# A change to a kernel

A Trainium2 kernel in Tile. Each change is traced through the code before it is run; then its result is given, and at the end why.

## The inputs

The reference program's inputs, by name, type and shape:

~~~text
x: float32 [64, 32, 512]
cond_128: float32 [64, 128]
fside_S_0: float32 [32]
L0_cond_W0: float32 [128, 128]
L0_cond_b0: float32 [128]
L0_cond_W1: float32 [128, 128]
L0_cond_b1: float32 [128]
L0_cond_W2: float32 [128, 8]
L0_cond_b2: float32 [8]
L0_cond_weight: float32 [8, 32, 32, 1]
L0_cond_bias_k: float32 [8, 32]
L0_attn_in_proj_w: float32 [10304, 512]
L0_attn_conv_weight: float32 [6144, 4]
L0_attn_conv_bias: float32 [6144]
L0_attn_dt_bias: float32 [64]
L0_attn_A_log: float32 [64]
L0_attn_D: float32 [64]
L0_attn_norm_weight: float32 [4096]
L0_attn_out_proj_w: float32 [512, 4096]
L0_cond2_weight: float32 [32, 8, 9]
L0_cond2_c_weight: float32 [32, 128]
L0_ffn_weight: float32 [512, 512]
L0_ffn_bias: float32 [512]
L0_ffn_centroids: float32 [64, 512]
L0_ffn_assignments: int32 [512]
~~~

## The kernel

This version passes the check below.

~~~python
from contextlib import ExitStack
import concourse.bass as bass
import concourse.tile as tile
from concourse import mybir
from concourse._compat import with_exitstack
F32 = mybir.dt.float32
F32R = mybir.dt.float32r
BF16 = mybir.dt.bfloat16
AF = mybir.ActivationFunctionType
ALU = mybir.AluOpType
AX = mybir.AxisListType
PSUM = bass.MemoryType.PSUM
DRAM = bass.MemoryType.DRAM
P = 128
NB = 64
L = 32
DM = 512
NG = 8
HPG = 8
NT = 4
TOK = 512
NBG = 4
KC = 4
EPS = 1e-05
THRESHOLD = 0.01
INV_TEMPERATURE = 10.0
@with_exitstack
def mamba_block_kernel(
    ctx: ExitStack,
    tc: tile.TileContext,
    x_in, pack1, pack2, wk, win, wdt, wout, tw, wf, bf, cent, asg, cl_in, out,
):
    nc = tc.nc
    const = ctx.enter_context(tc.tile_pool(name="const", bufs=1))
    dram = ctx.enter_context(tc.tile_pool(name="dram", bufs=1, space=DRAM))
    x1_d = [dram.tile([16, L, DM], F32, tag=f"x1_{t}", name=f"x1_{t}") for t in range(NT)]
    wsp_d = [
        dram.tile([P, 2, KC, P], F32, tag=f"wsp_{n}", name=f"wsp_{n}") for n in range(10 * NG)
    ]
    wos_d = [dram.tile([P, 2, KC, DM], F32, tag=f"wos_{g}", name=f"wos_{g}") for g in range(NG)]
    da_d = [dram.tile([16, 64, L], F32, tag=f"da_{t}", name=f"da_{t}") for t in range(NT)]
    PACK1 = (("condT", NB), ("w0", P), ("w1", P), ("w2", 8), ("b2", 8), ("b0", 1), ("b1", 1))
    PACK2 = (
        ("ident", P), ("cw", P), ("convw", 192), ("convb", 48), ("dsk", 32), ("nw", 32),
        ("same", L), ("pick", 8), ("bk", L), ("dtb", 1), ("alog", 1), ("fs", 1),
    )
    def packed(ap, fields, name, eng):
        n = sum(f[1] for f in fields)
        t = const.tile([P, n], F32, tag=name, name=name)
        eng.dma_start(out=t, in_=ap)
        r, at = {}, 0
        for k, m in fields:
            r[k] = t[:, at : at + m]
            at += m
        return r
    k1 = packed(pack1, PACK1, "pack1", nc.sync)
    ones = const.tile([P, P], F32, tag="ones", name="ones")
    nc.vector.memset(ones, 1.0)
    warm = const.tile([P, 1], F32, tag="warm", name="warm")
    nc.scalar.activation(warm, ones[:, 0:1], AF.Gelu)
    mhalf = const.tile([P, NBG], F32, tag="mhalf", name="mhalf")
    nc.vector.memset(mhalf, -0.5)
    main = ExitStack()
    sb = main.enter_context(tc.tile_pool(name="sb", bufs=1))
    ps = main.enter_context(tc.tile_pool(name="ps", bufs=1, space=PSUM))
    quad = ps.tile([P, 4, TOK], F32, tag="quad", name="quad", bufs=1)
    turn = [0]
    def bank():
        turn[0] = (turn[0] + 1) % 4
        return quad[:, turn[0], :]
    abd = const.tile([P, NBG, P], F32, tag="abd", name="abd")
    nc.vector.memset(abd, 0.0)
    bbd = const.tile([P, NBG, P], F32, tag="bbd", name="bbd")
    nc.vector.memset(bbd, 0.0)
    wk_s = const.tile([P, L, 8], F32, tag="wk_s", name="wk_s")
    nc.sync.dma_start(out=wk_s, in_=wk)
    acc_of = {}
    def load_acc(T):
        acc = sb.tile([P, NBG, DM], F32, tag="acc", name=f"acc{T}", bufs=2)
        nc.sync.dma_start(
            out=acc,
            in_=x_in[16 * T : 16 * T + 16].rearrange("(g b) s d -> (b s) g d", g=NBG),
        )
        acc_of[T] = acc
    load_acc(0)
    k2 = packed(pack2, PACK2, "pack2", nc.sync)
    ident, same, bk_s = k2["ident"], k2["same"], k2["bk"]
    convw_s = k2["convw"].rearrange("p (c k) -> p c k", k=4)
    convb_s, dsk_s, nw_s, dtb_s = k2["convb"], k2["dsk"], k2["nw"], k2["dtb"]
    h1_ps = ps.tile([P, NB], F32, tag="gs", name="h1_ps", bufs=1)
    nc.tensor.matmul(h1_ps, lhsT=k1["w0"], rhs=k1["condT"], start=True, stop=True)
    h1 = const.tile([P, NB], F32, tag="h1", name="h1")
    nc.scalar.activation(h1, h1_ps, AF.Gelu, bias=k1["b0"])
    h2_ps = ps.tile([P, NB], F32, tag="gs", name="h2_ps", bufs=1)
    nc.tensor.matmul(h2_ps, lhsT=k1["w1"], rhs=h1, start=True, stop=True)
    h2 = const.tile([P, NB], F32, tag="h2", name="h2")
    nc.scalar.activation(h2, h2_ps, AF.Gelu, bias=k1["b1"])
    agg_of = {}
    def attend(T):
        h2r = sb.tile([P, 16, L], F32, tag="y", name=f"h2r{T}", bufs=3)
        nc.vector.tensor_copy(
            h2r, h2[:, 16 * T : 16 * T + 16].unsqueeze(2).to_broadcast([P, 16, L])
        )
        lg_ps = ps.tile([P, NBG, 8], F32, tag="gs", name=f"lg_ps{T}", bufs=1)
        for bg in range(NBG):
            nc.tensor.matmul(
                lg_ps[:, bg, :],
                lhsT=h2r[:, 4 * bg : 4 * bg + 4, :].rearrange("p b i -> p (b i)"),
                rhs=k1["w2"],
                start=True,
                stop=True,
            )
        full = [P, NBG, 8]
        lg = sb.tile(full, F32, tag="lg", name=f"lg{T}", bufs=1)
        nc.vector.tensor_tensor(lg, lg_ps, k1["b2"].unsqueeze(1).to_broadcast(full), ALU.add)
        mx = sb.tile([P, NBG], F32, tag="mx", name=f"mx{T}", bufs=2)
        nc.vector.tensor_reduce(mx, lg, AX.X, ALU.max)
        nc.vector.tensor_tensor(lg, lg, mx.unsqueeze(2).to_broadcast(full), ALU.subtract)
        att = sb.tile(full, F32, tag="att", name=f"att{T}", bufs=1)
        nc.scalar.activation(att, lg, AF.Exp)
        sm = sb.tile([P, NBG], F32, tag="sm", name=f"sm{T}", bufs=2)
        nc.vector.tensor_reduce(sm, att, AX.X, ALU.add)
        nc.vector.reciprocal(sm, sm)
        nc.vector.tensor_tensor(att, att, sm.unsqueeze(2).to_broadcast(full), ALU.mult)
        agg = sb.tile([P, NBG, L], F32, tag="agg", name=f"agg{T}", bufs=1)
        nc.vector.tensor_tensor(lg, att, k2["pick"].unsqueeze(1).to_broadcast(full), ALU.mult)
        asel = sb.tile([P, NBG], F32, tag="asel", name=f"asel{T}", bufs=1)
        nc.vector.tensor_reduce(asel, lg, AX.X, ALU.add)
        tmps = {}
        for bg in (3, 0, 1, 2):
            tmp = sb.tile([P, L, 8], F32, tag="aggt", name=f"aggt{T}_{bg}", bufs=2)
            (nc.gpsimd if bg == 3 else nc.vector).tensor_tensor(
                tmp, wk_s, att[:, bg, :].unsqueeze(1).to_broadcast([P, L, 8]), ALU.mult
            )
            tmps[bg] = tmp
            if bg < 3:
                nc.vector.tensor_reduce(agg[:, bg, :], tmp, AX.X, ALU.add)
        nc.vector.tensor_reduce(agg[:, 3, :], tmps[3], AX.X, ALU.add)
        for q in range(4):
            r = slice(32 * q, 32 * q + 32)
            nc.vector.tensor_copy(abd[r, :, r], agg[r])
            nc.gpsimd.tensor_tensor(
                bbd[r, :, r],
                asel[r].unsqueeze(2).to_broadcast([32, NBG, L]),
                bk_s[r, :].unsqueeze(1).to_broadcast([32, NBG, L]),
                ALU.mult,
            )
    def mm_split(o, a_hi, a_lo, b_hi, b_lo, n):
        last = 3 * n - 1
        j = 0
        for a, b in ((a_hi, b_hi), (a_lo, b_hi), (a_hi, b_lo)):
            for k in range(n):
                nc.tensor.matmul(o, lhsT=a(k), rhs=b(k), start=j == 0, stop=j == last)
                j += 1
    hid_of = {}
    def cond(T):
        acc = acc_of[T]
        hid = sb.tile([P, 2, KC, TOK], F32R, tag="hid", name=f"hid{T}", bufs=1)
        hid_hi, hid_lo = hid[:, 0], hid[:, 1]
        hid_of[T] = (hid_hi, hid_lo)
        h_of = []
        for k in range(KC):
            h_ps = ps.tile([P, TOK], F32, tag="mm", name=f"h_ps{T}_{k}", bufs=3)
            for bg in range(NBG):
                nc.tensor.matmul(
                    h_ps[:, 128 * bg : 128 * bg + 128],
                    lhsT=acc[:, bg, 128 * k : 128 * k + 128],
                    rhs=abd[:, bg, :],
                    start=True,
                    stop=True,
                )
            if k == 0:
                b_ps = bank()
                nc.tensor.matmul(
                    b_ps, lhsT=ones, rhs=bbd.rearrange("p g t -> p (g t)"), start=True, stop=True
                )
                cb_t = sb.tile([P, TOK], F32, tag="y", name=f"cb{T}", bufs=3)
                nc.scalar.copy(cb_t, b_ps)
            h_sb = sb.tile(
                [P, TOK], F32, tag=("y", "y2")[k // 2], name=f"h_sb{T}_{k}", bufs=3
            )
            nc.vector.tensor_tensor(
                h_sb.rearrange("p (q g t) -> p g q t", q=4, g=NBG),
                h_ps.rearrange("p (g q t) -> p g q t", q=4, g=NBG),
                cb_t.rearrange("p (g q t) -> p g q t", q=4, g=NBG),
                ALU.add,
            )
            nc.scalar.copy(hid_hi[:, k, :], h_sb)
            h_of.append(h_sb)
        for k in range(KC):
            nc.vector.tensor_tensor(
                hid_lo[:, k, :], h_of[k], hid_hi[:, k, :].bitcast(F32), ALU.subtract
            )
    ctxT = const.tile([P, NB], F32, tag="ctxT", name="ctxT")
    wdt_hi = const.tile([P, KC, P], F32R, tag="wdt_hi", name="wdt_hi")
    wdt_lo = const.tile([P, KC, P], F32R, tag="wdt_lo", name="wdt_lo")
    e1 = const.tile([P, 1], F32, tag="e1", name="e1")
    e2 = const.tile([P, 1], F32, tag="e2", name="e2")
    def setup_rest():
        wdt_s = sb.tile([P, KC, P], F32, tag="dt", name="wdt_s", bufs=1)
        nc.sync.dma_start(out=wdt_s, in_=wdt)
        nc.scalar.copy(wdt_hi, wdt_s)
        nc.vector.tensor_tensor(wdt_lo, wdt_s, wdt_hi.bitcast(F32), ALU.subtract)
        ac = const.tile([P, 2], F32, tag="ac", name="ac")
        nc.vector.tensor_scalar(ac[:, 0:1], k2["alog"], 88.0, None, ALU.min)
        nc.vector.tensor_scalar(ac[:, 1:2], k2["alog"], 88.0, 0.0, ALU.subtract, ALU.max)
        nc.vector.tensor_scalar(ac[:, 1:2], ac[:, 1:2], 80.0, None, ALU.min)
        nc.scalar.activation(e1, ac[:, 0:1], AF.Exp)
        nc.scalar.activation(e2, ac[:, 1:2], AF.Exp)
        ct_ps = ps.tile([P, NB], F32, tag="gs", name="ct_ps", bufs=1)
        nc.tensor.matmul(ct_ps, lhsT=k2["cw"], rhs=k1["condT"], start=True, stop=True)
        nc.vector.tensor_scalar(ctxT, ct_ps, k2["fs"], None, ALU.add)
    dtt_of = {}
    def dt_stage(T):
        hid_hi, hid_lo = hid_of[T]
        d_ps = ps.tile([P, TOK], F32, tag="mm", name=f"d_ps{T}", bufs=3)
        mm_split(
            d_ps,
            lambda k: wdt_hi[:, k, :],
            lambda k: wdt_lo[:, k, :],
            lambda k: hid_hi[:, k, :],
            lambda k: hid_lo[:, k, :],
            KC,
        )
        w = sb.tile([P, 5, 256], F32, tag="dt", name=f"dt{T}", bufs=1)
        v, e, s, q, m = (w[:, n] for n in range(5))
        dv = d_ps.rearrange("p (q f g t) -> p f g q t", q=4, f=2, g=2)
        for r, f in ((slice(0, 64), 0), (slice(64, 128), 1)):
            nc.vector.tensor_scalar(
                v[r].rearrange("p (g q t) -> p g q t", g=2, q=4), dv[r, f], dtb_s[r], None, ALU.add
            )
        nc.scalar.activation(e, v, AF.Abs)
        nc.scalar.activation(e, e, AF.Exp, scale=-1.0)
        nc.vector.tensor_scalar(s, e, 2.0, None, ALU.add)
        nc.vector.reciprocal(s, s)
        nc.vector.tensor_tensor(s, s, e, ALU.mult)
        nc.vector.tensor_tensor(e, s, s, ALU.mult)
        nc.vector.tensor_scalar(q, e, 1.0 / 15.0, None, ALU.mult)
        for c in (13.0, 11.0, 9.0, 7.0, 5.0, 3.0):
            nc.vector.scalar_tensor_tensor(q, q, 1.0 / c, e, ALU.add, ALU.mult)
        nc.vector.scalar_tensor_tensor(q, q, 1.0, s, ALU.add, ALU.mult)
        nc.vector.tensor_scalar(v, v, 0.0, None, ALU.max)
        nc.vector.scalar_tensor_tensor(v, q, 2.0, v, ALU.mult, ALU.add)
        nc.vector.tensor_scalar(m, v, e1, 1.0e4, ALU.mult, ALU.min)
        nc.vector.tensor_scalar(m, m, e2, 200.0, ALU.mult, ALU.min)
        nc.scalar.activation(m, m, AF.Exp, scale=-1.0)
        mv = m.rearrange("h (b t) -> h b t", t=L)
        nc.vector.memset(mv[:, :, 0:1], 0.0)
        for f in range(2):
            nc.sync.dma_start(
                out=da_d[T][8 * f : 8 * f + 8].rearrange("b h t -> h b t"),
                in_=mv[64 * f : 64 * f + 64],
            )
        t_ps = ps.tile([P, 2, 2, 64], F32, tag="gs", name=f"t_ps{T}", bufs=1)
        for k in range(2):
            nc.tensor.transpose(
                t_ps[:, k].rearrange("p f h -> p (f h)"), v[:, 128 * k : 128 * k + 128], ident
            )
        dtt = sb.tile([P, 2, 2, 64], F32, tag="dtt", name=f"dtt{T}", bufs=2)
        nc.scalar.copy(dtt, t_ps.rearrange("p k f h -> p f k h"))
        dtt_of[T] = dtt.rearrange("p f k h -> p (f k) h")
    ORDER = [("z", 0), ("x", 0), ("z", 1), ("x", 1), ("z", 2), ("x", 2),
             ("z", 3), ("x", 3), ("B", 0), ("C", 0)]
    def chunk_id(g, kind, c):
        if kind == "z":
            return 4 * g + c
        if kind == "x":
            return 32 + 4 * g + c
        return (64 if kind == "B" else 72) + g
    raws = {}
    splits = {}
    def w_tile(n):
        return sb.tile([P, 2, KC, P], F32R, tag="wsp", name=f"wsp{n}", bufs=6)
    def w_load(n):
        i, c = divmod(n, 10)
        if i >= NT * NG:
            return
        if i >= NG:
            w = w_tile(n)
            nc.sync.dma_start(out=w.bitcast(F32), in_=wsp_d[n % (10 * NG)])
            splits[n] = w
            return
        w = sb.tile([P, KC, P], F32, tag="raw", name=f"w{n}", bufs=4)
        nc.sync.dma_start(out=w, in_=win[chunk_id(i % NG, *ORDER[c])])
        raws[n] = w
    def w_split(n):
        if n >= NG * 10:
            return
        w = raws.pop(n)
        t = w_tile(n)
        nc.scalar.copy(t[:, 0], w)
        nc.gpsimd.tensor_tensor(t[:, 1], w, t[:, 0].bitcast(F32), ALU.subtract)
        splits[n] = t
    keep = []
    state = {}
    def chunk(i, c):
        n = 10 * i + c
        g = i % NG
        kind, k = ORDER[c]
        st = state[i]
        w_load(n + 5)
        w_split(n + 3)
        for m, t in keep:
            nc.sync.dma_start(out=wsp_d[m], in_=t.bitcast(F32))
        keep.clear()
        w2 = splits.pop(n)
        if i < NG:
            keep.append((n, w2))
        hi, lo = w2[:, 0], w2[:, 1]
        hid_hi, hid_lo = hid_of[i // NG]
        o = ps.tile([P, TOK], F32, tag="mm", name=f"mm{n}", bufs=3)
        mm_split(
            o,
            lambda q: hi[:, q, :],
            lambda q: lo[:, q, :],
            lambda q: hid_hi[:, q, :],
            lambda q: hid_lo[:, q, :],
            KC,
        )
        tag, bufs = {"B": ("B", 2), "C": ("C", 2), "x": ("x", 8), "z": ("z", 6)}[kind]
        t = sb.tile([P, TOK], F32, tag=tag, name=f"{kind}{n}", bufs=bufs)
        if kind == "z":
            nc.scalar.activation(t, o, AF.Silu)
        else:
            cc = chunk_id(g, kind, k) - 32
            nc.scalar.activation(
                t, o, AF.Identity, bias=convb_s[:, cc : cc + 1], scale=convw_s[:, cc, 3:4]
            )
            ov = o.rearrange("p (b t) -> p b t", t=L)
            tv = t.rearrange("p (b t) -> p b t", t=L)
            for d in (1, 2, 3):
                nc.vector.scalar_tensor_tensor(
                    tv[:, :, d:],
                    ov[:, :, : L - d],
                    convw_s[:, cc, 3 - d : 4 - d],
                    tv[:, :, d:],
                    ALU.mult,
                    ALU.add,
                )
            nc.scalar.activation(t, t, AF.Silu)
        if kind == "x":
            if k == 0:
                st["xs"] = sb.tile([P, 4, NBG, 4, L], F32, tag="xs", name=f"xs{i}", bufs=1)
            nc.vector.transpose(
                st["xs"][:, :, :, k].rearrange("p b g c -> p (b g) c"),
                t.rearrange("p (n t) -> p n t", t=L),
            )
        st[(kind, k)] = t
    def da_load(i):
        T, g = divmod(i, NG)
        da = sb.tile([P, NBG, HPG * L], F32, tag="da", name=f"da{i}", bufs=1)
        for q in range(4):
            src = da_d[T].rearrange("(g b) h t -> b g (h t)", b=4)[
                q, :, HPG * L * g : HPG * L * (g + 1)
            ]
            nc.sync.dma_start(
                out=da[32 * q : 32 * q + 32], in_=src.partition_broadcast(32)
            )
        state[i]["da"] = da
    def scan(i):
        T, g = divmod(i, NG)
        st = state[i]
        src = sb.tile([P, NBG, HPG, L], F32, tag="src", name=f"src{i}", bufs=1)
        for bg in range(NBG):
            nc.gpsimd.tensor_tensor(
                src[:, bg],
                dtt_of[T][:, bg, HPG * g : HPG * g + HPG].unsqueeze(2).to_broadcast([P, HPG, L]),
                same.unsqueeze(1).to_broadcast([P, HPG, L]),
                ALU.mult,
            )
        flat = src.rearrange("p g h t -> p (g h t)")
        nc.vector.tensor_tensor_scan(
            flat, st.pop("da").rearrange("p g x -> p (g x)"), flat, 0.0, ALU.mult, ALU.add
        )
        st["dec"] = src
    def gram(i):
        st = state[i]
        g_ps = ps.tile([P, NBG, L], F32, tag="gs", name=f"g_ps{i}", bufs=1)
        for bg in range(NBG):
            for q in range(4):
                c = slice(128 * q + 32 * bg, 128 * q + 32 * bg + 32)
                nc.tensor.matmul(
                    g_ps[32 * q : 32 * q + 32, bg, :],
                    lhsT=st[("B", 0)][:, c], rhs=st[("C", 0)][:, c], start=True, stop=True,
                )
        st["g_ps"] = g_ps
    def decay(i):
        st = state[i]
        dec, g_ps = st["dec"], st.pop("g_ps")
        nc.vector.tensor_tensor(
            dec, dec, g_ps.unsqueeze(2).to_broadcast([P, NBG, HPG, L]), ALU.mult
        )
    def x_move(i):
        xs = state[i].pop("xs")
        xt = sb.tile([P, NBG, 4, 4, L], F32, tag="xt", name=f"xt{i}", bufs=1)
        for q in range(4):
            for b in range(4):
                nc.sync.dma_start(
                    out=xt[32 * b : 32 * b + 32, :, :, q, :],
                    in_=xs[32 * q : 32 * q + 32, b],
                )
        state[i]["xt"] = xt.rearrange("p g c q x -> p g c (q x)")
    def burst(i):
        st = state[i]
        xt, m = st.pop("xt"), st.pop("dec")
        yv = quad.rearrange("p q (c g t) -> p q c g t", c=4, g=NBG)
        for c in range(4):
            for bg in range(NBG):
                for q in range(4):
                    r = slice(32 * q, 32 * q + 32)
                    for half in range(2):
                        nc.tensor.matmul(
                            yv[64 * half : 64 * half + 64, q, c, bg, :],
                            lhsT=xt[r, bg, c, 64 * half : 64 * half + 64],
                            rhs=m[r, bg, 2 * c + half, :],
                            start=True,
                            stop=True,
                        )
    def yend(i, c):
        g = i % NG
        st = state[i]
        cc = 4 * g + c
        y = sb.tile([P, TOK], F32, tag="y", name=f"y{i}_{c}", bufs=3)
        nc.vector.scalar_tensor_tensor(
            y.rearrange("p (q x) -> p q x", q=4),
            st.pop(("x", c)).rearrange("p (q x) -> p q x", q=4),
            dsk_s[:, cc : cc + 1],
            quad[:, :, 128 * c : 128 * c + 128],
            ALU.mult,
            ALU.add,
        )
        y2 = sb.tile([P, TOK], F32, tag="y2", name=f"y2{i}_{c}", bufs=3)
        nc.scalar.activation(y2, y, AF.Square)
        if c == 0:
            st["y2"] = y2
        else:
            nc.gpsimd.tensor_tensor(y2, st["y2"], y2, ALU.add)
            st["y2"] = y2
        z = st.pop(("z", c))
        nc.vector.scalar_tensor_tensor(
            z, y, nw_s[:, cc : cc + 1], z, ALU.mult, ALU.mult
        )
        if c == 0:
            st["yhi"] = sb.tile([P, 4, TOK], F32R, tag="yhi", name=f"yhi{i}", bufs=1)
            st["ylo"] = sb.tile([P, 4, TOK], F32R, tag="ylo", name=f"ylo{i}", bufs=1)
        hi, lo = (
            st[k][:, c, :].rearrange("p (g q t) -> p q g t", g=NBG, q=4) for k in ("yhi", "ylo")
        )
        zv = z.rearrange("p (q g t) -> p q g t", g=NBG, q=4)
        nc.scalar.copy(hi, zv)
        nc.vector.tensor_tensor(lo, zv, hi.bitcast(F32), ALU.subtract)
    def sumsq(i):
        st = state[i]
        ys = st.pop("y2")
        yt = sb.tile([P, 16, L], F32, tag="y2", name=f"yt{i}", bufs=3)
        nc.vector.transpose(yt.rearrange("p b c -> p (b c)"), ys)
        part = sb.tile([P, 16], F32, tag="part", name=f"part{i}", bufs=2)
        nc.vector.tensor_reduce(part, yt, AX.X, ALU.add)
        st["part"] = part
    def sumsq2(i):
        st = state[i]
        part = st.pop("part")
        s_ps = ps.tile([P, NBG], F32, tag="gs", name=f"s_ps{i}", bufs=1)
        pv = part.rearrange("p (b g) -> p b g", b=4)
        for q in range(4):
            nc.tensor.matmul(
                s_ps[32 * q : 32 * q + 32, :], lhsT=same, rhs=pv[:, q, :], start=True, stop=True
            )
        var = sb.tile([P, NBG], F32, tag="var", name=f"var{i}", bufs=2)
        nc.vector.tensor_scalar(var, s_ps, 1.0 / 512.0, EPS, ALU.mult, ALU.add)
        r = sb.tile([P, NBG], F32, tag="r", name=f"r{i}", bufs=2)
        nc.gpsimd.tensor_tensor(r, var, mhalf, ALU.pow)
        st["r"] = r
    wo_of = {}
    def wo_load(i):
        T, g = divmod(i, NG)
        t = sb.tile([P, 2, 4, DM], F32R, tag="wo", name=f"wo{i}", bufs=1)
        wo_of[i] = (t[:, 0], t[:, 1])
        if T:
            for h in range(2):
                nc.sync.dma_start(out=t[:, h].bitcast(F32), in_=wos_d[g][:, h])
            return
        for k in range(4):
            w = sb.tile([P, DM], F32, tag="raw", name=f"wor{i}_{k}", bufs=4)
            nc.sync.dma_start(out=w, in_=wout[g, :, k, :])
            nc.scalar.copy(t[:, 0, k, :], w)
            nc.gpsimd.tensor_tensor(t[:, 1, k, :], w, t[:, 0, k, :].bitcast(F32), ALU.subtract)
        nc.sync.dma_start(out=wos_d[g], in_=t.bitcast(F32))
    def outp(i, bg):
        T, g = divmod(i, NG)
        st = state[i]
        hi, lo = wo_of[i]
        c = slice(128 * bg, 128 * bg + 128)
        o = quad[:, bg, :]
        mm_split(
            o,
            lambda k: st["yhi"][:, k, c],
            lambda k: st["ylo"][:, k, c],
            lambda k: hi[:, k, :],
            lambda k: lo[:, k, :],
            4,
        )
        st[("o", bg)] = o
    def outp_end(i, bg):
        T, g = divmod(i, NG)
        st = state[i]
        o = st.pop(("o", bg))
        acc = acc_of[T]
        nc.vector.scalar_tensor_tensor(
            acc[:, bg, :], o, st["r"][:, bg : bg + 1], acc[:, bg, :], ALU.mult, ALU.add
        )
        if g == NG - 1:
            nc.gpsimd.dma_start(
                out=x1_d[T][4 * bg : 4 * bg + 4].rearrange("b s d -> (b s) d"),
                in_=acc[:, bg, :],
            )
    for n in range(4):
        w_load(n)
    attend(0)
    for n in range(3):
        w_split(n)
    w_load(4)
    p_of, c2_of, ffn = {}, {}, {}
    hits = {}
    def p_load(j):
        pr = sb.tile([P, 4, 130], F32, tag="raw", name=f"pr{j}", bufs=4)
        T, jj = divmod(j, 4)
        nc.vector.memset(pr[:, :, 0:1], 0.0)
        nc.vector.memset(pr[:, :, 129:130], 0.0)
        for f in range(4):
            nc.sync.dma_start(
                out=pr[32 * f : 32 * f + 32, :, 1:129],
                in_=x1_d[T][4 * jj : 4 * jj + 4, :, 128 * f : 128 * f + 128].rearrange(
                    "b s m -> s b m"
                ),
            )
        p_of[j] = pr
    def split_load(src, shape, name, tg, bufs):
        raw = sb.tile(shape, F32, tag="raw", name=name + "r", bufs=4)
        nc.sync.dma_start(out=raw, in_=src)
        hi = sb.tile(shape, F32R, tag=tg, name=name + "h", bufs=bufs)
        lo = sb.tile(shape, F32R, tag=tg, name=name + "l", bufs=bufs)
        nc.scalar.copy(hi, raw)
        nc.gpsimd.tensor_tensor(lo, raw, hi.bitcast(F32), ALU.subtract)
        ffn[name] = (hi, lo)
    def ffn_start():
        split_load(tw, [P, 3, P], "tw", "x", 8)
        for j in range(3):
            p_load(j)
        p_split(0)
        p_split(1)
        ffn["qsel"] = const.tile([P, 16], F32, tag="qsel", name="qsel")
        ffn["ones"] = const.tile([P, P], BF16, tag="ones_b", name="ones_b")
        nc.vector.memset(ffn["ones"], 1.0)
    def p_split(j):
        pr = p_of.pop(j)
        t = sb.tile([P, 2, 4, 130], F32R, tag="wsp", name=f"ps{j}", bufs=6)
        hi, lo = t[:, 0], t[:, 1]
        nc.scalar.copy(hi, pr)
        nc.gpsimd.tensor_tensor(lo, pr, hi.bitcast(F32), ALU.subtract)
        ffn[("p", j)] = (hi, lo)
    def c2_tiles(T):
        if T == 0:
            t = sb.tile([P, 2, 4, TOK], F32R, tag="hid", name="c2_0", bufs=1)
            return t[:, 0], t[:, 1]
        if T == 2:
            return tuple(
                sb.tile([P, 4, TOK], F32R, tag=tg, name=f"c2_2_{tg}", bufs=1)
                for tg in ("xs", "c2x")
            )
        tags = (("acc", 2), ("xt", 1)) if T == 1 else (("yhi", 1), ("ylo", 1))
        return tuple(
            sb.tile([P, 4, TOK], F32R, tag=tg, name=f"c2_{T}_{tg}", bufs=nb) for tg, nb in tags
        )
    def conv(j):
        if j + 3 < 16:
            p_load(j + 3)
        if j + 2 < 16:
            p_split(j + 2)
        tw_hi, tw_lo = ffn["tw"]
        hi, lo = ffn.pop(("p", j))
        o = ps.tile([P, 4, P], F32, tag="mm", name=f"cv{j}", bufs=3)
        mm_split(
            o,
            lambda k: tw_hi[:, k, :],
            lambda k: tw_lo[:, k, :],
            lambda k: hi[:, :, k : k + 128],
            lambda k: lo[:, :, k : k + 128],
            3,
        )
        c2 = sb.tile([P, 4, P], F32, tag="BC"[j % 2], name=f"c2s{j}", bufs=2)
        nc.vector.tensor_tensor(
            c2, o, ctxT[:, 4 * j : 4 * j + 4].unsqueeze(2).to_broadcast([P, 4, P]), ALU.add
        )
        ffn[("c2", j)] = c2
    def c2_xpose(j):
        T, jj = divmod(j, 4)
        c2 = ffn.pop(("c2", j))
        if jj == 0:
            c2_of[T] = c2_tiles(T)
        o = bank().rearrange("p (b f o) -> p b f o", b=4, f=4)
        for b in range(4):
            nc.tensor.transpose(o[:, b].rearrange("p f o -> p (f o)"), c2[:, b, :], ident)
        src = o.rearrange("p b f o -> p f b o")
        cols = slice(128 * jj, 128 * jj + 128)
        hi, lo = (t[:, :, cols].rearrange("p f (b o) -> p f b o", o=L) for t in c2_of[T])
        nc.scalar.copy(hi, src)
        nc.vector.tensor_tensor(lo, src, hi.bitcast(F32), ALU.subtract)
    def route(T):
        ct_hi, ct_lo = ffn["ct"]
        c2_hi, c2_lo = c2_of[T]
        o = ps.tile([64, TOK], F32, tag="mm", name=f"lo{T}", bufs=3)
        mm_split(
            o,
            lambda k: ct_hi[:, k, :],
            lambda k: ct_lo[:, k, :],
            lambda k: c2_hi[:, k, :],
            lambda k: c2_lo[:, k, :],
            4,
        )
        ls = sb.tile([64, TOK], F32, tag="y2", name=f"ls{T}", bufs=3)
        nc.scalar.copy(ls, o)
        ffn[("ls", T)] = ls
    def route2(T):
        ls = ffn.pop(("ls", T))
        t_ps = ps.tile([P, NBG, 64], F32, tag="gs", name=f"lt{T}", bufs=1)
        for bg in range(NBG):
            nc.tensor.transpose(
                t_ps[:, bg, :], ls[:, 128 * bg : 128 * bg + 128], ident[:64, :64]
            )
        full = [P, NBG, 64]
        mx = sb.tile([P, NBG], F32, tag="mx", name=f"rmx{T}", bufs=2)
        nc.vector.tensor_reduce(mx, t_ps, AX.X, ALU.max)
        d = sb.tile(full, F32, tag="aggt", name=f"d{T}", bufs=2)
        nc.vector.tensor_tensor(d, t_ps, mx.unsqueeze(2).to_broadcast(full), ALU.subtract)
        nc.scalar.activation(d, d, AF.Exp, scale=INV_TEMPERATURE)
        sm = sb.tile([P, NBG], F32, tag="sm", name=f"rsm{T}", bufs=2)
        nc.vector.tensor_reduce(sm, d, AX.X, ALU.add)
        nc.vector.reciprocal(sm, sm)
        nc.vector.tensor_tensor(d, d, sm.unsqueeze(2).to_broadcast(full), ALU.mult)
        hit = sb.tile(full, BF16, tag="hit", name=f"hit{T}", bufs=4)
        nc.vector.tensor_scalar(hit, d, THRESHOLD, None, ALU.is_gt)
        nc.vector.tensor_reduce(ffn["qsel"][:, 4 * T : 4 * T + 4], hit, AX.X, ALU.max)
        hits[T] = hit
    units = [lambda j=j: conv(j) for j in range(4)]
    for j in range(16):
        units.append(lambda j=j: c2_xpose(j))
        if j < 12:
            units.append(lambda j=j: conv(j + 4))
        if j % 4 == 0 and j:
            units.append(lambda j=j: route(j // 4 - 1))
        if j % 4 == 1 and j > 1:
            units.append(lambda j=j: route2(j // 4 - 1))
    def unit(n=1):
        for _ in range(n):
            units.pop(0)()
    NI = NT * NG
    def out_step(i, bg):
        outp(i, bg)
        if bg == 0:
            sumsq2(i)
        outp_end(i, bg)
        if bg == 3:
            state.pop(i)
            wo_of.pop(i)
    order = ExitStack()
    order.enter_context(tc.manual_schedule(engines={mybir.EngineType.PE}))
    cond(0)
    setup_rest()
    for i in range(NI):
        j = i - 1
        T, g = divmod(i, NG)
        state[i] = {}
        chunk(i, 0)
        if j >= 0:
            burst(j)
        else:
            wo_load(0)
        chunk(i, 1)
        chunk(i, 2)
        if g == 0:
            dt_stage(T)
        if j >= 0:
            yend(j, 0)
        chunk(i, 3)
        chunk(i, 4)
        if j >= 0:
            yend(j, 1)
        chunk(i, 5)
        if g == NG - 1 and T + 1 < NT:
            load_acc(T + 1)
        chunk(i, 6)
        if j >= 0:
            yend(j, 2)
        chunk(i, 7)
        x_move(i)
        da_load(i)
        chunk(i, 8)
        if j >= 0:
            yend(j, 3)
            sumsq(j)
        if g == 4 and T + 1 < NT:
            attend(T + 1)
        chunk(i, 9)
        if g == NG - 1 and T + 1 < NT:
            cond(T + 1)
        if i == NI - 1:
            ffn_start()
        if j >= 0:
            out_step(j, 0)
        scan(i)
        if j >= 0:
            out_step(j, 1)
        gram(i)
        if j >= 0:
            out_step(j, 2)
        decay(i)
        if j >= 0:
            out_step(j, 3)
            wo_load(i)
    j = NI - 1
    unit(2)
    burst(j)
    unit(2)
    for c in range(4):
        yend(j, c)
    split_load(cent, [P, 4, 64], "ct", "z", 6)
    sumsq(j)
    for bg in range(4):
        out_step(j, bg)
    wf_t = sb.tile([P, 2, 4, DM], F32R, tag="wo", name="wf_t", bufs=1)
    wf_hi, wf_lo = wf_t[:, 0], wf_t[:, 1]
    for k in range(4):
        unit(2)
        wr = sb.tile([P, DM], F32, tag="raw", name=f"wfr{k}", bufs=4)
        nc.sync.dma_start(out=wr, in_=wf[:, k, :])
        nc.scalar.copy(wf_hi[:, k, :], wr)
        nc.gpsimd.tensor_tensor(wf_lo[:, k, :], wr, wf_hi[:, k, :].bitcast(F32), ALU.subtract)
    asg_i = sb.tile([64, DM], mybir.dt.int32, tag="y2", name="asg_i", bufs=3)
    nc.sync.dma_start(out=asg_i, in_=asg.partition_broadcast(64))
    cl = const.tile([64, 2], F32, tag="cl", name="cl")
    nc.sync.dma_start(out=cl, in_=cl_in)
    asg_f = sb.tile([64, DM], F32, tag="y2", name="asg_f", bufs=3)
    nc.vector.tensor_copy(asg_f, asg_i)
    oh = sb.tile([64, DM], BF16, tag="B", name="oh", bufs=2)
    nc.vector.tensor_scalar(oh, asg_f, cl[:, 0:1], None, ALU.is_equal)
    oh2 = sb.tile([64, DM], BF16, tag="B", name="oh2", bufs=2)
    nc.vector.tensor_scalar(oh2, asg_f, cl[:, 1:2], None, ALU.is_equal)
    nc.vector.tensor_tensor(oh, oh, oh2, ALU.max)
    br = sb.tile([P, 2, DM], F32, tag="da", name="br", bufs=1)
    bias_b, rsel = br[:, 0], br[:, 1]
    nc.sync.dma_start(out=bias_b, in_=bf.partition_broadcast(P))
    unit(len(units))
    fo, x1t = {}, {}
    def x1_load(j):
        T, jj = divmod(j, 4)
        tg, nb = (("raw", 4), ("x", 8))[j % 2]
        x1 = sb.tile([P, DM], F32, tag=tg, name=f"x1s{j}", bufs=nb)
        nc.sync.dma_start(
            out=x1, in_=x1_d[T][4 * jj : 4 * jj + 4].rearrange("b s d -> (b s) d")
        )
        x1t[j] = x1
    def dense(j, lo=0, hi=DM):
        T, jj = divmod(j, 4)
        cols = slice(128 * jj, 128 * jj + 128)
        c2_hi, c2_lo = c2_of[T]
        if (j + (lo > 0)) % 2:
            o = bank()[:, : hi - lo]
        else:
            o = ps.tile([P, hi - lo], F32, tag="mm", name=f"fo{j}_{lo}", bufs=3)
        mm_split(
            o,
            lambda k: c2_hi[:, k, cols],
            lambda k: c2_lo[:, k, cols],
            lambda k: wf_hi[:, k, lo:hi],
            lambda k: wf_lo[:, k, lo:hi],
            4,
        )
        fo[(j, lo)] = o
    for j in range(6):
        x1_load(j)
    dense(0)
    route(3)
    dense(1)
    route2(3)
    dense(2)
    cnt_ps = ps.tile([64, 2], F32, tag="gs", name="cnt_ps", bufs=1)
    for n in range(16):
        nc.tensor.matmul(
            cnt_ps, lhsT=hits[n // 4][:, n % 4, :], rhs=ffn["ones"][:, 0:2],
            start=n == 0, stop=n == 15,
        )
    csel = const.tile([64, 1], F32, tag="csel", name="csel")
    nc.vector.tensor_scalar(csel, cnt_ps[:, 0:1], 0.5, None, ALU.is_gt)
    crep = const.tile([64, P], BF16, tag="crep", name="crep")
    nc.vector.tensor_scalar(crep, ffn["ones"][:64, :], csel, None, ALU.mult)
    dense(3)
    r_ps = ps.tile([P, DM], F32, tag="gs", name="r_ps", bufs=1)
    nc.tensor.matmul(r_ps, lhsT=crep, rhs=oh, start=True, stop=True)
    nc.scalar.copy(rsel, r_ps)
    bm = sb.tile([P, DM], F32, tag="dt", name="bm", bufs=1)
    nc.vector.tensor_tensor(bm, bias_b, rsel, ALU.mult)
    def finish(j, lo=0, hi=DM):
        q = ffn["qsel"][:, j : j + 1]
        o = fo.pop((j, lo))
        x1 = x1t[j]
        nc.vector.scalar_tensor_tensor(
            x1[:, lo:hi], bm[:, lo:hi], q, x1[:, lo:hi], ALU.mult, ALU.add
        )
        d = sb.tile([P, hi - lo], F32, tag="y", name=f"fd{j}_{lo}", bufs=3)
        nc.vector.scalar_tensor_tensor(d, o, q, rsel[:, lo:hi], ALU.mult, ALU.mult)
        nc.vector.tensor_tensor(d, d, x1[:, lo:hi], ALU.add)
        nc.sync.dma_start(
            out=out[4 * j : 4 * j + 4].rearrange("b s d -> (b s) d")[:, lo:hi], in_=d
        )
    for j in range(4, 16):
        if j + 2 < 16:
            x1_load(j + 2)
        finish(j - 4)
        if j < 15:
            dense(j)
    dense(15, 0, 256)
    for j in range(12, 15):
        finish(j)
    dense(15, 256, 512)
    finish(15, 0, 256)
    finish(15, 256, 512)
    order.close()
    main.close()
_INS = ["x_in", "pack1", "pack2", "wk", "win", "wdt", "wout", "tw", "wf", "bf", "cent", "asg", "cl_in"]
def _layout(inputs):
    import numpy as np
    g = {k: np.asarray(v) for k, v in inputs.items()}
    def dperm(a, axis):
        a = np.moveaxis(a, axis, -1)
        s = a.shape
        a = a.reshape(s[:-1] + (128, 4)).swapaxes(-1, -2).reshape(s)
        return np.moveaxis(a, -1, axis)
    def col(v):
        return v.reshape(-1, 1)
    r = {}
    r["x_in"] = dperm(g["x"], 2)
    r["wk"] = np.tile(g["L0_cond_weight"][..., 0].transpose(2, 1, 0), (4, 1, 1))
    bk = np.zeros((32, 32), np.float32)
    bk[:8] = g["L0_cond_bias_k"]
    g1 = [
        g["cond_128"].T, g["L0_cond_W0"], g["L0_cond_W1"], g["L0_cond_W2"],
        np.tile(g["L0_cond_b2"], (128, 1)), col(g["L0_cond_b0"]), col(g["L0_cond_b1"]),
    ]
    r["pack1"] = np.concatenate(g1, axis=1)
    g2 = [
        np.eye(128, dtype=np.float32),
        np.tile(g["L0_cond2_c_weight"].T, (1, 4)),
        g["L0_attn_conv_weight"].reshape(48, 128, 4).transpose(1, 0, 2).reshape(128, 192),
        g["L0_attn_conv_bias"].reshape(48, 128).T,
        np.repeat(g["L0_attn_D"], 64).reshape(32, 128).T,
        g["L0_attn_norm_weight"].reshape(32, 128).T,
        np.tile(np.eye(32, dtype=np.float32), (4, 1)),
        np.tile(np.eye(32, 8, dtype=np.float32), (4, 1)),
        np.tile(bk, (4, 1)),
        col(np.tile(g["L0_attn_dt_bias"], 2)),
        col(np.tile(g["L0_attn_A_log"], 2)),
        col(np.tile(g["fside_S_0"], 4)),
    ]
    r["pack2"] = np.concatenate(g2, axis=1)
    w = dperm(g["L0_attn_in_proj_w"], 1)
    r["win"] = w[:10240].reshape(80, 128, 4, 128).transpose(0, 3, 2, 1)
    r["wdt"] = np.tile(w[10240:].reshape(64, 4, 128).transpose(2, 1, 0), (1, 1, 2))
    r["wout"] = dperm(g["L0_attn_out_proj_w"], 0).T.reshape(8, 4, 128, 512).transpose(0, 2, 1, 3)
    cw9 = g["L0_cond2_weight"]
    tw = np.zeros((4, 32, 3, 4, 32), np.float32)
    for f in range(4):
        for d in range(3):
            for f2 in range(4):
                k = 4 + 4 * (d - 1) + f - f2
                if 0 <= k < 9:
                    for q in range(4):
                        s = slice(8 * q, 8 * q + 8)
                        tw[f, s, d, f2, s] = cw9[s, :, k].T
    r["tw"] = tw.reshape(128, 3, 128)
    wf = dperm(dperm(g["L0_ffn_weight"], 0), 1)
    r["wf"] = wf.T.reshape(4, 128, 512).transpose(1, 0, 2)
    r["bf"] = dperm(g["L0_ffn_bias"], 0)
    r["cent"] = dperm(g["L0_ffn_centroids"], 1).T.reshape(4, 128, 64).transpose(1, 0, 2)
    r["asg"] = dperm(g["L0_ffn_assignments"], 0)
    c = np.arange(64, dtype=np.float32)
    r["cl_in"] = np.stack([c, np.arange(-64, 0).astype(np.float32)], axis=1)
    return {k: np.ascontiguousarray(v) for k, v in r.items()}
def kernel(**inputs):
    import numpy as _np
    import concourse.bacc as _bacc
    import concourse.tile as _tile
    from concourse import mybir as _mybir
    from concourse.bass_utils import run_bass_kernel_spmd as _run
    nc = _bacc.Bacc("TRN2", target_bir_lowering=False, num_devices=1)
    arrays, args = {}, []
    laid = _layout(inputs)
    for name in _INS:
        a = laid[name]
        arrays[f"in_{name}_dram"] = a
        args.append(
            nc.dram_tensor(f"in_{name}_dram", a.shape, _mybir.dt.from_np(a.dtype), kind="ExternalInput").ap()
        )
    args.append(
        nc.dram_tensor("out_0_dram", (64, 32, 512), _mybir.dt.from_np(_np.dtype("float32")), kind="ExternalOutput").ap()
    )
    with _tile.TileContext(nc) as tc:
        mamba_block_kernel(tc, *args)
    r = _run(nc, [arrays], core_ids=[0])
    o = r.results[0]["out_0_dram"].reshape(64, 32, 4, 128)
    return _np.ascontiguousarray(o.transpose(0, 1, 3, 2)).reshape(64, 32, 512)
~~~

## The check

Each version is built for the chip and then run in the instruction-level simulator with its race detector on. The run must end, and the outputs must be finite and agree with the reference within bounds. A version can fail by a data race, a semaphore race, a deadlock, NaN or inf, wrong values, a read of memory that it has not written, or a refusal by the build. The simulator fills memory that was never written with NaN and refuses most reads of bytes that still belong to an earlier tile. Tile gives a tile its slot at its first write; tiles of one tag take their slots in the order in which the code first writes them, while other ready work may be reordered; a deadlock over slots is found when the kernel is built. The race detector takes semaphore waits and drains, with what follows from them, as order. Queue order serves between TensorE's matmuls and transposes, except in the row-tile case below; on another engine it does not order a compute instruction's write after an earlier compute instruction's read, whatever the distance. It also counts as data races, when nothing orders them, two engines on one PSUM bank and 32-partition quadrant, reads included; two matmuls from different row tiles of one tiling mode into one bank and quadrant; and two Pool instructions in which different Q7 cores both read or both write the same 16 partitions, the cores being counted from each operand's start partition. A wait on an engine's compute instruction covers its earlier compute instructions. Most reads of SBUF or PSUM bytes last written under another tensor's name are refused, padding included.

## Change 1, to the kernel above

~~~diff
--- before.py
+++ after.py
@@ -338,14 +338,16 @@
                     ALU.add,
                 )
             nc.scalar.activation(t, t, AF.Silu)
-        if kind == "x":
-            if k == 0:
-                st["xs"] = sb.tile([P, 4, NBG, 4, L], F32, tag="xs", name=f"xs{i}", bufs=1)
-            nc.vector.transpose(
-                st["xs"][:, :, :, k].rearrange("p b g c -> p (b g) c"),
-                t.rearrange("p (n t) -> p n t", t=L),
-            )
         st[(kind, k)] = t
+    def flip(i, k):
+        st = state[i]
+        t = st[("x", k)]
+        if k == 0:
+            st["xs"] = sb.tile([P, 4, NBG, 4, L], F32, tag="xs", name=f"xs{i}", bufs=1)
+        nc.vector.transpose(
+            st["xs"][:, :, :, k].rearrange("p b g c -> p (b g) c"),
+            t.rearrange("p (n t) -> p n t", t=L),
+        )
     def da_load(i):
         T, g = divmod(i, NG)
         da = sb.tile([P, NBG, HPG * L], F32, tag="da", name=f"da{i}", bufs=1)
@@ -448,6 +450,9 @@
         )
         zv = z.rearrange("p (q g t) -> p q g t", g=NBG, q=4)
         nc.scalar.copy(hi, zv)
+        st["rest"] = (lo, zv, hi)
+    def ylow(i):
+        lo, zv, hi = state[i].pop("rest")
         nc.vector.tensor_tensor(lo, zv, hi.bitcast(F32), ALU.subtract)
     def sumsq(i):
         st = state[i]
@@ -664,7 +669,7 @@
             state.pop(i)
             wo_of.pop(i)
     order = ExitStack()
-    order.enter_context(tc.manual_schedule(engines={mybir.EngineType.PE}))
+    order.enter_context(tc.manual_schedule(engines={mybir.EngineType.PE, mybir.EngineType.DVE}))
     cond(0)
     setup_rest()
     for i in range(NI):
@@ -674,42 +679,39 @@
         chunk(i, 0)
         if j >= 0:
             burst(j)
+            yend(j, 0)
         else:
             wo_load(0)
         chunk(i, 1)
-        chunk(i, 2)
-        if g == 0:
-            dt_stage(T)
+        for c in range(1, 4):
+            if j >= 0:
+                ylow(j)
+                yend(j, c)
+            chunk(i, 2 * c)
+            if g == 0 and c == 1:
+                dt_stage(T)
+            flip(i, c - 1)
+            if g == NG - 1 and c == 2 and T + 1 < NT:
+                load_acc(T + 1)
+            chunk(i, 2 * c + 1)
         if j >= 0:
-            yend(j, 0)
-        chunk(i, 3)
-        chunk(i, 4)
-        if j >= 0:
-            yend(j, 1)
-        chunk(i, 5)
-        if g == NG - 1 and T + 1 < NT:
-            load_acc(T + 1)
-        chunk(i, 6)
-        if j >= 0:
-            yend(j, 2)
-        chunk(i, 7)
-        x_move(i)
+            ylow(j)
         da_load(i)
         chunk(i, 8)
+        flip(i, 3)
+        x_move(i)
         if j >= 0:
-            yend(j, 3)
             sumsq(j)
         if g == 4 and T + 1 < NT:
             attend(T + 1)
         chunk(i, 9)
+        scan(i)
         if g == NG - 1 and T + 1 < NT:
             cond(T + 1)
         if i == NI - 1:
             ffn_start()
         if j >= 0:
             out_step(j, 0)
-        scan(i)
-        if j >= 0:
             out_step(j, 1)
         gram(i)
         if j >= 0:
@@ -724,6 +726,7 @@
     unit(2)
     for c in range(4):
         yend(j, c)
+        ylow(j)
     split_load(cent, [P, 4, 64], "ct", "z", 6)
     sumsq(j)
     for bg in range(4):
~~~

### Trace

1. The hunks, in order.
- Hunk 1 moves the `nc.vector.transpose` into `xs` (tag "xs", 1 slot) out of `chunk` into `flip(i, k)`, which reads `st[("x", k)]`.
- Hunk 2 moves the subtract into `ylo` out of `yend` into `ylow`, through `st["rest"]`. The `z` tile (tag "z", 6 slots) lives longer.
- Hunk 3 adds DVE to `manual_schedule`, from `cond(0)` to the end.
- Hunk 4 reorders the loop: `yend` earlier, `da_load` before `x_move`, `scan` before `cond` and `out_step(j, 0)`.
- Hunk 5 adds `ylow(j)` after each tail `yend`.
- No tag, `bufs` or shape changes, so the space totals stay.

2. Does `flip` read a written tile? `ORDER` puts x0..x3 at chunks 1, 3, 5, 7. `flip(i, c - 1)` for c = 1, 2, 3 follows chunks 2, 4, 6, and `flip(i, 3)` follows chunk 8. Each x tile is already written, and it is popped only by `yend` one trip later. `x_move(i)` follows `flip(i, 3)`, so all four k planes of `xs` exist. The single `xs` slot is freed by `x_move(j)` in the trip before.

3. Is `rest` overwritten or missing? For j ≥ 0 the sequence is yend0, ylow, yend1, ylow, yend2, ylow, yend3, then `ylow(j)` before `da_load`. That gives four stores and four pops, alternating. All four `ylo` planes precede `out_step(j, 0)`. At i = 0 neither function is called, and the tail alternates too.

4. `manual_schedule`'s body is not printed. The trace takes DVE, like PE, to run in code order. The question is whether a DVE write waits for a slot whose release depends on a later DVE instruction.

5. Slots in the main loop, middle trip.
- "z": 4 of j plus chunk 0 make 5. `ylow` frees z(j,0) before chunk 2, so the peak is 5 of 6.
- "x": at most 8 of 8, and fewer since each `yend` frees one.
- "y2": the running sum plus one tile, then `yt`, within 3.
- "gs": `g_ps(j)` is freed by `decay(j)` in the previous trip, ahead of `t_ps` or `lg_ps`. `s_ps` is freed by `var` before `gram`.
- `yhi` and `ylo` are freed by `outp(j-1, 3)`.
Every release lies earlier in the code than the write that needs it.

6. `dt_stage` at g = 0. PE's `t_ps` transposes wait for DVE's `v`, which queues behind `yend(j, 1)`. That needs `burst(j)`, already earlier on PE. `d_ps` takes an "mm" slot beside chunk 2's, and chunk 1's was freed by its DVE taps. No cycle forms.

7. The moved `scan(i)`. `src` (1 slot) was freed by `burst(j)`. `da` is written by `da_load(i)` from `da_d[T]`, which `dt_stage` wrote at g = 0, as it did `dtt_of[T]`. `decay(i)` still follows both `scan` and `gram`. `load_acc(T+1)` at g = 7 takes the slot of acc(T−1), freed at g = 0.

8. `cond` and `attend` under fixed order. `cond` holds `cb_t`, `h_sb0`, `h_sb1` in "y" (3 of 3) and two tiles in "y2", with the `yend` and `sumsq` tiles already released. `b_ps` and `outp` write `quad` after all four `yend` reads. In `attend`, "aggt" keeps tmp3 in one slot while tmp0, tmp1, tmp2 each get their reduce before the next write. The tight "wsp" count at n = 75..79 is released by PE and sync DMAs, with no DVE part.

9. The tail, tag "B" (2 slots). After the four `unit(2)` calls the units run are xpose0..3 and conv0..7. `c2s4` and `c2s6` hold both "B" slots when DVE reaches `oh` and `oh2`, and their readers come later in the code. Can PE free them while DVE stands still?
- `oh` needs xpose4's transposes. They read `c2s4`, written earlier, into bank a, whose xpose0 readers are earlier on DVE and ACT. They run.
- `oh2` needs xpose6. PE's order is conv8, route(0), xpose5, conv9, route2(0), xpose6. p8 and p9 were split in conv6 and conv7. "mm" holds conv8, route(0) and conv9, 3 of 3. `ls0` finds a "y2" slot beside `asg_f`, and "gs" is free. xpose5 and xpose6 use banks a+1 and a+2, last read by xpose1 and xpose2.
PE reaches xpose6 and `oh2` gets its slot.

10. `oh` then keeps one "B" slot until `r_ps`, and `c2s8` takes the slot `oh2` leaves.
- `c2s10` waits for xpose8. PE runs conv10, xpose7 (bank a+3), conv11 (p11 split in conv9), xpose8 (bank a, xpose4's `lo` earlier on DVE).
- `c2s12` waits for xpose10. PE runs conv12, route(1) (its `lo` from xpose7 precedes the stall), xpose9, conv13 (p13 split in conv11, third "mm" slot), route2(1) (`lt0` released by DVE earlier), xpose10 (bank a+2, xpose6's readers done).
- `c2s14` waits for xpose12. PE runs conv14, xpose11, conv15 (p15 split in conv13), xpose12.
At each stall PE advances at most three banks past the last one DVE has drained, so the four-bank rotation of `bank()` never lands on an undrained bank. Tag "C" keeps both slots, and each odd tile is freed before the tile two places after it in that tag is written.

11. The final part. "raw" holds x1s0, 2, 4, 6 (4 of 4), and x1s8 follows `finish(0)`. "mm" holds fo0, route(3), fo2, and fo4 comes after `finish(0)`. `cnt_ps` follows `lt3`'s DVE readers and `r_ps` follows `csel`. dense(9) reuses dense(1)'s bank after `finish(1)`. All releases precede their needs.

12. Races. The Trainium skill's page "VectorE: DVE Perf Modes" states that a same-engine read after a write is unsafe without a semaphore, so DVE's queue order is not counted on. The moved operations keep their operands on the same tracked tiles, and Tile derives waits from those accesses: `ylow` on ACT's `hi` copy and on the `z` product, `flip` on ACT's Silu. `burst` is unchanged, with row tile q in bank q. No new pair of engines meets on one PSUM bank outside the tracked `quad`.

13. Weighing. Values are unchanged, because each moved operation still falls between its producer and its consumer. The riskiest place is the `oh2` write and the later `c2` writes on tag "B", which now stall DVE in order. `turn[0] = (turn[0] + 1) % 4` and the `p_split(j + 2)` lookahead let PE free each slot without DVE. The margin is thin and rests on bank-level tracking in `quad`, so a deadlock at build is the main alternative. The version is expected to pass.

Verdict before the run: it passes the check (chance of passing: 77 in 100).

### Result

The version deadlocked.

~~~text
DeadlockException: Deadlock detected!
Tile x1s13_17192 (needed by I-17193, InstDMACopy from kernel.py::762) is waiting for a slot of tag 'x' of pool 'sb' (bufs=8); all of that tag's slots are held by twh_16029, twl_16030, x1s11_17153, x1s1_16937, x1s3_16941, x1s5_16945, x1s7_17075, x1s9_17114.
Tile oh2_16607 (needed by I-16608, InstTensorScalarPtr from kernel.py::751) is waiting for a slot of tag 'B' of pool 'sb' (bufs=2); all of that tag's slots are held by c2s6_16561, oh_16605.
If the tiles on a line above must be live at the same time, raise bufs= for their tag or give some of them another tag.
  line 910, in kernel: with _tile.TileContext(nc) as tc:
~~~

## Trying a fix

The message stops `oh2_16607` on tag `B`, both slots held by `c2s6_16561` and `oh_16605`. `c2s6` is read only by `c2_xpose(6)`, coded after `oh2`; once `manual_schedule` includes DVE, nothing on DVE may pass `oh2`. `oh` got c2s4's slot, so `c2_xpose(4)` ran on PE, but its `lo` subtract sits behind `oh2`. PE likely stops at the next `quad` write, waiting for that subtract; the message does not show it. `x1s13_17192` merely follows: `twh_16029` and `twl_16030` stay until `conv(15)`, the six odd x1 tiles until `finish`. A repair can give `oh` and `oh2` slots released earlier in the code. Tag `dtt` has two, last read by `scan`, and no later user. Moving both also spares `c2s8` onwards from sharing `B` with the long-lived `oh`.

~~~diff
--- before.py
+++ after.py
@@ -746,7 +746,7 @@
     asg_f = sb.tile([64, DM], F32, tag="y2", name="asg_f", bufs=3)
     nc.vector.tensor_copy(asg_f, asg_i)
-    oh = sb.tile([64, DM], BF16, tag="B", name="oh", bufs=2)
+    oh = sb.tile([64, DM], BF16, tag="dtt", name="oh", bufs=2)
     nc.vector.tensor_scalar(oh, asg_f, cl[:, 0:1], None, ALU.is_equal)
-    oh2 = sb.tile([64, DM], BF16, tag="B", name="oh2", bufs=2)
+    oh2 = sb.tile([64, DM], BF16, tag="dtt", name="oh2", bufs=2)
     nc.vector.tensor_scalar(oh2, asg_f, cl[:, 1:2], None, ALU.is_equal)
     nc.vector.tensor_tensor(oh, oh, oh2, ALU.max)
~~~

`oh` and `oh2` take slots whose last readers are earlier `scan` calls, so DVE no longer waits for later PE work. `c2s8` then needs only `c2_xpose(4)`, and every later even tile likewise needs an earlier transpose. A `dtt` slot is 1024 bytes per partition, exactly the size of `oh`, so the space total stays. The remaining risk is a race or another stall that this deadlock hid; the other tail slots all look released in code order. Chance of passing: 85 in 100.

The patched version passed the check.

The pass confirms that placing `oh` and `oh2` on tag "B" was the fault, and that no further deadlock or race stood behind it in the check; the patched version was not run on a chip. It does not confirm the likely wait on `quad`. The patch cures the fault and takes back no part of the change. The two tag moves were tested only together. The code shows no other place to mend.

## Why change 1 failed

The deciding rule comes from the code and the message: a write on an engine held to code order is safe when its slot is released by work coded before it. A slot whose release is coded later depends on another engine getting there while the first stands still.

The same `oh` and `oh2` lines stand in the passing kernel. There only PE was in `manual_schedule`, so DVE could run later ready work while `oh2` waited.

On a chip. The build stops while the instructions are being ordered, so no program exists and nothing reaches a chip.

The trace in hindsight. Step 9 reached the right tile and closed it wrongly: "PE reaches xpose6 and `oh2` gets its slot." The step checked slots and bank numbers. It then assumed that no PE instruction from `conv(8)` to `c2_xpose(6)` is ordered after DVE work coded behind `oh2`.

The printed code shows that `bank()` returns slices of the one tile `quad`, which the `lo` subtracts of `c2_xpose(4)` and `c2_xpose(5)` read from behind `oh2`. It also shows that the release of `c2s6`, unlike those in step 5, is coded after the write that needs it.

Step 13 admitted that the margin "rests on bank-level tracking in `quad`" and still forecast a pass, so the verdict rested on unchecked builder behaviour. Its claim that the code lets "PE free each slot without DVE" failed for `c2s6`. The stalls of step 10 rest on the same assumption and were never reached; in the patched version they do not arise, since `oh` no longer keeps a "B" slot.

To carry over. When an engine is added to `manual_schedule`, check every first write on that engine, unchanged code included, for a slot whose holder's last reader is coded later. Treat such a write as a likely deadlock when anything on the way to the release needs work that the stalled engine has yet to do, such as the read of a tile that the releasing engine must write again.
